# A change to a kernel

A Trainium2 kernel in raw Bass. Each change is traced through the code before it is run; then its result is given, and at the end why.

## The inputs

From the reference program:

~~~python
kernel_name = 'mk_conv_seq_d2_conv_nchw512_r4_034d18'
~~~

The reference program's inputs, by name, type and shape:

~~~text
x: float32 [32, 128, 32, 32]
L0_conv_W_theta: float32 [64, 128]
L0_conv_b_theta: float32 [64]
L0_conv_W_phi: float32 [64, 128]
L0_conv_b_phi: float32 [64]
L0_conv_W_fuse: float32 [128, 128]
L0_conv_b_fuse: float32 [128]
L1_conv_gn_w: float32 [128]
L1_conv_gn_b: float32 [128]
L1_conv_q_w: float32 [128, 128]
L1_conv_q_b: float32 [128]
L1_conv_k_w: float32 [128, 128]
L1_conv_k_b: float32 [128]
L1_conv_v_w: float32 [128, 128]
L1_conv_v_b: float32 [128]
L1_conv_p_w: float32 [128, 128]
L1_conv_p_b: float32 [128]
~~~

## The kernel

This version passes the check below. Parts that the changes do not touch are left out, as marked.

~~~python
from contextlib import ExitStack
from collections import namedtuple
from math import log
import concourse.bass as bass
from concourse import mybir
F32 = mybir.dt.float32
F32R = mybir.dt.float32r
F16 = mybir.dt.float16
ALU = mybir.AluOpType
ACT = mybir.ActivationFunctionType
AX = mybir.AxisListType
C = 128
D = 64
P = 128
HALF = 512
EPS = 1e-5
GROUPS = 32
SLOTS = 16
PHASE = 8
GROUP = 4
PV_LAG = 6
OUT_LAG = 10
Y_LAG = 2
TURNED = 3
COPIED = 0
LO_SLOTS = {0: 2, 4: 7, 8: 10, 12: 14}
PART = (0, 1, 0, 2, 1, 0, 1, 2) * 2
PARTS = 3
PAIRS = 3
E_SCALE = 32768.0
V_TOP = 16384.0
BOUND_MIN = 1e-20
NORM_MAX = 64.0
BOUNDS = {"pv": 1, "q": 2, "k": 3}
UNITS = {0: "gn1", 1: "gn2", 2: "v1", 4: "k0", 5: "k1", 6: "q0", 7: "q1", 8: "w0", 9: "w1", 10: "tp0", 12: "tp1",
         14: "mx", 15: "v0"}
STAGE = {"v1": 0, "k0": 1, "k1": 0, "q0": 1, "q1": 0, "w0": 1, "w1": 0, "v0": 1}
SPLIT_LAG = {"v1": 2, "k0": 1, "k1": 1, "q0": 1, "q1": 1, "w0": 1, "w1": 2, "v0": 1}
STAGES = 2
XR_SLOT = 0
XS_SLOT = 1
X_MAX_SLOT = 7
X_SLOT = 8
X_LO_SLOTS = (9, 11)
H_SLOT = 2
H_LO_SLOTS = (3, 4)
RES_SLOTS = (5, 12)
PHI_SLOTS = {11: "tp0", 13: "tp1"}
INS = ["x", "w_theta_t", "w_phi_t", "w_fuse_t", "q_w_t", "k_w_t", "p_w_t", "v_w", "vectors", "ident",
       "group_avg"]
B_TP, B_FUSE, B_Q, B_K, B_V, B_P, GN_W, GN_B = range(8)
It = namedtuple("It", "i like round")
def attention_pair(nc: bass.Bass, x, w_theta_t, w_phi_t, w_fuse_t, q_w_t, k_w_t, p_w_t, v_w, vectors,
                   ident_in, group_avg_in, y):
    NB, _, N = x.shape
    KB = N // P
    assert N == PHASE * P == 2 * HALF and NB >= 8
    def tile_at(g):
        i, s = divmod(g, SLOTS)
        return int(0 <= i < NB) if s < PHASE else int(1 <= i <= NB)
    def group_at(g):
        return int(g % GROUP == GROUP - 1 and tile_at(g))
    def crossed_at(g):
        return int(tile_at(g) and g % GROUP not in (TURNED, COPIED))
    def copied_at(g):
        return int(tile_at(g) and g % GROUP == COPIED)
    def turned_at(g):
        return int(tile_at(g) and g % GROUP == TURNED)
    def unit_at(g):
        i, s = divmod(g, SLOTS)
        name = UNITS.get(s)
        if name in ("tp0", "tp1", "v0", "mx"):
            return int(-1 <= i <= NB - 2)
        if name == "v1":
            return int(0 <= i < NB)
        return int(name is not None and 1 <= i <= NB)
    def kind_at(kinds):
        return lambda g: int(UNITS.get(g % SLOTS, "-")[0] in kinds and unit_at(g))
    tp_at, staged_at, mx_at = kind_at("t"), kind_at("qkvw"), kind_at("m")
    taken_at = kind_at("gtqkvw")
    def gn1_at(g):
        return int(UNITS.get(g % SLOTS) == "gn1" and unit_at(g))
    def h_at(g):
        i, s = divmod(g, SLOTS)
        return int(s == H_SLOT and 1 <= i <= NB)
    def x_at(g):
        i, s = divmod(g, SLOTS)
        return int(s == X_SLOT and -1 <= i <= NB - 2)
    def xr_at(g):
        i, s = divmod(g, SLOTS)
        return int(s == XR_SLOT and 0 <= i < NB)
    def out0_at(g):
        return int(group_at(g - OUT_LAG + 3) and (g - OUT_LAG) % SLOTS < PHASE)
    def out1_at(g):
        return int(group_at(g - OUT_LAG + 3) and (g - OUT_LAG) % SLOTS >= PHASE)
    def count(what, i, s):
        return sum(what(g) for g in range(-SLOTS, SLOTS * i + s))
    def value(at, it):
        now = at(it.like)
        if isinstance(it.i, int):
            return now
        return it.round * (at(it.like + 1) - now) + now
    def before(what, it, s):
        return value(lambda i: count(what, i, s), it)
    def here(what, it, s):
        return bool(what(SLOTS * it.like + s))
    def part(s):
        return PART[s % SLOTS]
    def part_before(i, s):
        g = SLOTS * i + s
        return next((p for p in range(g - 1, -1, -1) if tile_at(p) and part(p) == part(g)), None)
    def until_part_before(kind, it, s):
        return value(lambda i: count(kind, 0, (part_before(i, s) or 0) + 1), it)
    def same_pair(s):
        return lambda g: int(tile_at(g) and g % GROUP == s % GROUP)
    def same_group(s):
        return lambda g: int(group_at(g) and g // GROUP % 2 == s // GROUP % 2)
    def or_none(value):
        return max(value, 0) if isinstance(value, int) else value
    def et_free(it, s):
        return value(lambda i: count(group_at, i - 1, s - s % GROUP + GROUP), it)
    def iterations(eng, body, first):
        for i in range(first, 2):
            body(It(i, i, 0))
        with eng.Fori(0, NB - 3) as j:
            body(It(j + 2, 2, j))
        for i in range(NB - 1, NB + 2):
            body(It(i, i, 0))
    with ExitStack() as ctx:
        def sb(name, shape, dt=F32):
            return ctx.enter_context(nc.sbuf_tensor(name, shape, dt))
        def ps(name, shape):
            return ctx.enter_context(nc.psum_tensor(name, shape, F32))
        def sem(name):
            return ctx.enter_context(nc.semaphore(name))
# ... lines 136 to 138 left out
        vec_ready = sb("vec_ready", [C, 3])
# ... lines 140 to 155 left out
        h_hi, h_lo = sb("h_hi", [C, N], F16), sb("h_lo", [C, N], F16)
        theta2 = sb("theta2", [C, N], F32R)
        phi2 = sb("phi2", [C, 2, N], F32R)
        q_hi, q_lo = sb("q_hi", [C, N], F32R), sb("q_lo", [C, N], F32R)
        k_hi, k_lo = sb("k_hi", [C, N], F32R), sb("k_lo", [C, N], F32R)
        v_hi = [sb(f"v_hi{n}", [P, KB, C], F16) for n in range(2)]
        v_lo = [sb(f"v_lo{n}", [P, KB, C], F16) for n in range(2)]
        stage = sb("stage", [P, STAGES, HALF])
        e = sb("e", [P, N])
        e_copied = sb("e_copied", [P, N])
        neg_shifted, log_e = sb("neg_shifted", [P, 1]), sb("log_e", [P, 1])
        e_factors = sb("e_factors", [P, GROUP])
        pair = sb("pair", [P, PAIRS, 2, N], F16)
# ... lines 169 to 178 left out
        unscale = {n: sb(f"unscale_{n}", [P, 1]) for n in "qk"}
        rden_row = sb("rden_row", [P, 2, HALF])
        rden_dram = nc.dram_tensor("rden_dram", (2, P, GROUP), F32).ap()
# ... lines 182 to 186 left out
        m_ps = ps("m_ps", [C, HALF])
# ... lines 188 to 199 left out
        s_scores = sem("scores_ready")
# ... lines 201 to 205 left out
        s_copied_hi, s_copied = sem("copied_pair_hi_ready"), sem("copied_pair_ready")
        s_pair_t = [sem(f"pair_transposed{n}") for n in range(PAIRS)]
# ... lines 208 to 214 left out
        s_taken = sem("value_product_taken")
        s_x1 = sem("x1_ready")
        s_y = sem("y_ready")
        s_unit = sem("unit_ready")
        s_evac = sem("unit_taken_by_act")
        s_theta = sem("theta_hi_ready")
        s_tp = sem("theta_phi_ready")
        s_w_abs = sem("weights_abs_ready")
        s_gn_abs, s_h_bound, s_h_max = sem("gn_abs_ready"), sem("h_bound_ready"), sem("h_max_ready")
        s_h_part, s_h_scale, s_gn_scaled = sem("h_part_ready"), sem("h_scale_ready"), sem("gn_scaled_ready")
# ... lines 225 to 230 left out
        s_clamped = [sem(f"bound_clamped{n}") for n in range(4)]
        s_scale = [sem(f"value_scale_ready{n}") for n in range(4)]
        s_den = sem("den_scaled_ready")
        s_phi = sem("phi_twice")
        s_split_hi = sem("unit_split_hi")
        s_split = sem("unit_split")
        s_xhi = sem("x_hi_ready")
        s_xsplit = sem("x_split")
# ... lines 239 to 243 left out
        s_hhi = sem("h_hi_ready")
        s_h32 = sem("h_ready")
        s_carrier = sem("wait_carrier")
        s_h = sem("h_split")
        block = ctx.enter_context(nc.Block())
        LOADS0 = ((w_tp[:, 0:D], w_theta_t), (w_tp[:, D:C], w_phi_t), (vec[:, :], vectors), (w_f[:, :], w_fuse_t))
        LOADS = ((ident[:, :], ident_in), (p_t[:, :], p_w_t), (v_n[:, :], v_w), (w_q[:, :], q_w_t),
                 (w_k[:, :], k_w_t), (group_avg[:, :], group_avg_in))
        def bounds_ps(n):
            return s_ps[:, PARTS - 1, (n - 1) * C:n * C]
        SPLITS = (("tp", w_tp), ("f", w_f), ("q", w_q), ("k", w_k), ("pv", w_pv))
        @block.sync
        def _(sp):
# ... lines 257 to 261 left out
            def batch(t, b):
                return t[b] if isinstance(b, int) else t[bass.ds(b, 1)].rearrange("a c n -> c (a n)")
            def transposes(it, s):
                if here(crossed_at, it, s - 2):
                    move(it, s - 2, crossed_at, s_pair)
                for t in [t for t in LO_SLOTS if LO_SLOTS[t] == s - 1]:
                    move(it, t, copied_at, s_copied)
            def move(it, t, kind, ready):
                if not here(kind, it, t):
                    return
                r = t % GROUP
                sp.wait_ge(ready, before(kind, it, t) + 1)
                sp.sem_inc(s_carrier)
                sp.wait_ge(s_pv, et_free(it, t))
                sp.sem_inc(s_carrier)
                sp.dma_start_transpose(et[:, t // GROUP % 4, r, :, :],
                                       pair[:, r, :, :].rearrange("q a n -> q (a n)")).then_inc(s_pair_t[r], 16)
            def reciprocals_out(it, s):
                first = s - 6
                if not (first % GROUP == 0 and here(tile_at, it, first)):
                    return
                n, g = before(group_at, it, first), first // GROUP % 2
                sp.wait_ge(s_rden, n + 1)
                sp.sem_inc(s_carrier)
                sp.wait_ge(s_rden_row[g], 16 * before(same_group(first), it, first))
                sp.sem_inc(s_carrier)
                sp.dma_start(rden_dram[g], rden[:, g, :]).then_inc(s_rden_dram[g], 16)
            def reciprocals_in(it, s):
                first = s - 7
                if not (first % GROUP == 0 and here(tile_at, it, first)):
                    return
                n, g = before(group_at, it, first), first // GROUP % 2
                sp.wait_ge(s_rden_dram[g], 16 * before(same_group(first), it, first) + 16)
                sp.sem_inc(s_carrier)
                sp.wait_ge(s_taken, or_none(n - 1))
                sp.sem_inc(s_carrier)
                sp.dma_start(rden_row[:, g, :],
                             rden_dram[g].rearrange("q t -> (q t)").partition_broadcast(P)).then_inc(s_rden_row[g], 16)
            def image_loads(it, s):
                if s == XS_SLOT and here(x_at, it, X_SLOT) and it.like != -1:
                    sp.wait_ge(s_xsplit, 2 * before(x_at, it, 0))
                    sp.sem_inc(s_carrier)
                    sp.wait_ge(s_x_max, before(x_at, it, 0))
                    sp.sem_inc(s_carrier)
                    sp.wait_ge(s_xr, before(xr_at, it, XS_SLOT))
                    sp.sem_inc(s_carrier)
                    sp.dma_start(xs[:, :], batch(x, it.i + 1)).then_inc(s_xs, 16)
            def stores(it, s):
                out = s - Y_LAG - 1
                if not here(out1_at, it, out):
                    return
                half = (out - OUT_LAG + PHASE) // GROUP
                cols = slice(half * HALF, (half + 1) * HALF)
                sp.wait_ge(s_y, before(out1_at, it, out) + 1)
                sp.sem_inc(s_carrier)
                sp.dma_start(batch(y, it.i - 2)[:, cols], y_sb[:, cols]).then_inc(s_store[half], 16)
            def phi_copies(it, s):
                unit = next((u for u, name in UNITS.items() if name == PHI_SLOTS.get(s)), None)
                if unit is None or not here(tp_at, it, unit):
                    return
                half = int(UNITS[unit][-1])
                cols = slice(half * HALF, (half + 1) * HALF)
                sp.wait_ge(s_tp, before(tp_at, it, unit) + 1)
                sp.sem_inc(s_carrier)
                sp.dma_start(phi2[0:D, :, cols].bitcast(F32), phi2[D:C, :, cols].bitcast(F32)).then_inc(s_phi, 16)
            def body(it):
                for s in range(SLOTS):
                    reciprocals_in(it, s)
                    transposes(it, s)
                    reciprocals_out(it, s)
                    image_loads(it, s)
                    stores(it, s)
                    phi_copies(it, s)
            iterations(sp, body, first=-1)
            for half in range(2):
                sp.wait_ge(s_store[half], 16 * NB)
        @block.tensor
        def _(pe):
            pe.wait_ge(s_weights, 2)
            def product(out, terms, start=True, stop=True):
                for n, (lhs_t, rhs) in enumerate(terms):
                    mm = pe.matmul(out, lhs_t, rhs, start=start and n == 0, stop=stop and n == len(terms) - 1)
                return mm
            def scores(it, s, half):
                if not here(tile_at, it, s):
                    return
                if half == 0:
                    last = part_before(it.like, s)
                    if last is not None and copied_at(last):
                        pe.wait_ge(s_exp, until_part_before(tile_at, it, s))
                    if last is not None and crossed_at(last):
                        pe.wait_ge(s_pair, until_part_before(crossed_at, it, s))
                    if last is not None and turned_at(last):
                        pe.wait_ge(s_tlo, until_part_before(turned_at, it, s))
                    if s == 0:
                        pe.wait_ge(s_phi, 16 * before(tp_at, it, 0))
                    if s == PHASE:
                        pe.wait_ge(s_split, before(staged_at, it, 7))
                    if s == PHASE + GROUP:
                        pe.wait_ge(s_split, before(staged_at, it, 8))
                out = s_ps[:, part(s), half * HALF:(half + 1) * HALF]
                t = s % PHASE
                qs, ks = slice(t * P, (t + 1) * P), slice(half * HALF, (half + 1) * HALF)
# ... lines 365 to 369 left out
                if half == 1:
                    mm.then_inc(s_scores, 1)
            def transposes(it, s):
                t = s - 1
                if not here(turned_at, it, t):
                    return
                pe.wait_ge(s_exp, before(tile_at, it, t) + 1)
                for kb in range(KB):
                    mm = pe.transpose(s_ps[:, part(t), kb * P:(kb + 1) * P], e[:, kb * P:(kb + 1) * P], ident[:, :])
                mm.then_inc(s_tr, 1)
            def values(it, s):
                quarter = (s - PV_LAG) % GROUP
                first = s - PV_LAG - quarter
                if not here(tile_at, it, first):
                    return
                layer = int(first % SLOTS >= PHASE)
                if quarter == 0:
                    for r in range(PAIRS):
                        pe.wait_ge(s_pair_t[r], 16 * before(same_pair(r), it, first + GROUP))
                    pe.wait_ge(s_tlo, before(turned_at, it, first + GROUP))
                    if first % SLOTS == 0:
                        pe.wait_ge(s_split, before(staged_at, it, first + 3))
                    if first % SLOTS == PHASE:
                        pe.wait_ge(s_split, before(staged_at, it, first + 4))
                    pe.wait_ge(s_taken, before(group_at, it, first))
                g = first // GROUP % 4
                for kb in (2 * quarter, 2 * quarter + 1):
                    mm = product(o_ps[:, :], [(v_hi[layer][:, kb, :], et[:, g, :, kb, :]),
# ... lines 398 to 400 left out
                if quarter == 3:
                    mm.then_inc(s_pv, 1)
            def unit(it, s):
                if not here(unit_at, it, s):
                    return
                name = UNITS[s]
                pe.wait_ge(s_evac, before(taken_at, it, s))
                pe.wait_ge(s_tp, before(tp_at, it, s))
                pe.wait_ge(s_bound[0], before(mx_at, it, s))
                if name == "gn1":
                    pe.wait_ge(s_mv, before(gn1_at, it, s) + 1)
# ... lines 412 to 415 left out
                elif name == "mx":
                    pe.wait_ge(s_w_abs, 1)
                    pe.wait_ge(s_x_row, before(mx_at, it, s) + 1)
                    mm = pe.matmul(m_ps[:, 0:C], x_max_row[:, :], w_f_abs[:, :], start=True, stop=True)
                else:
                    half = int(name[-1])
                    if name[0] in "tv":
                        pe.wait_ge(s_xsplit, 2 * before(x_at, it, s) - 1 + half)
                        hi, lo, w = x_hi, x_lo, w_hl["tp" if name[0] == "t" else "f"]
                    else:
                        pe.wait_ge(s_h, 2 * before(h_at, it, s) - 1 + half)
                        hi, lo, w = h_hi, h_lo, w_hl[{"k": "k", "q": "q", "w": "pv"}[name[0]]]
                    if name[0] in "vw":
                        for b in range(GROUP):
                            px = slice((GROUP * half + b) * P, (GROUP * half + b + 1) * P)
                            mm = product(m_ps[:, b * C:(b + 1) * C], [(hi[:, px], w[:, 0, :]), (lo[:, px], w[:, 0, :]),
                                                                      (hi[:, px], w[:, 1, :])])
                    else:
                        px = slice(half * HALF, (half + 1) * HALF)
                        mm = product(m_ps[:, :], [(w[:, 0, :], hi[:, px]), (w[:, 0, :], lo[:, px]),
                                                  (w[:, 1, :], hi[:, px])])
                mm.then_inc(s_unit, 1)
            def body(it):
                for s in range(SLOTS):
                    scores(it, s, 0)
                    scores(it, s, 1)
                    unit(it, s)
                    transposes(it, s)
                    values(it, s)
# ... lines 445 to 459 left out
        def _(act):
# ... lines 461 to 467 left out
            def take_unit(it, s):
                if not here(taken_at, it, s):
                    return
                name = UNITS[s]
                act.wait_ge(s_unit, before(unit_at, it, s) + 1)
                if name == "gn1":
                    nc.scalar.activation(gmv[:, :], m_ps[:, 0:2], ACT.Copy).then_inc(s_evac, 1)
                    return
                if name == "gn2":
                    nc.scalar.activation(gvar[:, :], m_ps[:, 0:1], ACT.Identity,
                                         bias=gmv[:, 1:2]).then_inc(s_evac, 1)
                    return
                if name[0] == "t":
                    cols = slice(int(name[-1]) * HALF, (int(name[-1]) + 1) * HALF)
                    act.wait_ge(s_scores, before(tile_at, it, PHASE))
                    nc.scalar.activation(theta2[0:D, cols], m_ps[0:D, :], ACT.Identity,
                                         bias=vec_ready[0:D, 0:1]).then_inc(s_theta, 1)
                    nc.scalar.activation(phi2[D:C, 0, cols], m_ps[D:C, :], ACT.Identity,
                                         bias=vec_ready[D:C, 0:1]).then_inc(s_evac, 1)
                    return
                act.wait_ge(s_split, or_none(before(staged_at, it, s) + 1 - STAGES))
                to = stage[:, STAGE[name], :]
                if name[0] == "v":
                    act.wait_ge(s_scale[0], before(mx_at, it, s))
                    nc.scalar.activation(to, m_ps[:, :], ACT.Identity, scale=v_scale[0][:, 0:1]).then_inc(s_evac, 1)
                elif name[0] == "w":
                    nc.scalar.activation(to, m_ps[:, :], ACT.Copy, scale=1 / V_TOP).then_inc(s_evac, 1)
                else:
                    bias = vec_ready[:, 1:2] if name[0] == "q" else vec[:, B_K:B_K + 1]
                    nc.scalar.activation(to, m_ps[:, :], ACT.Identity, scale=unscale[name[0]][:, 0:1],
                                         bias=bias).then_inc(s_evac, 1)
            def inputs_hi(it, s):
                if here(h_at, it, s):
                    act.wait_ge(s_gn, before(h_at, it, s) + 1)
                    act.wait_ge(s_unit, before(unit_at, it, 0))
                    nc.scalar.activation(h_hi[:, :], x1[:, :], ACT.Identity, scale=gn_a[:, 0:1],
                                         bias=gn_b[:, 0:1]).then_inc(s_hhi, 1)
            def exponentials(it, s):
                t = s - 1
# ... lines 507 to 523 left out
            def turned_hi(it, s):
                t = s - 2
                if not here(turned_at, it, t):
                    return
                act.wait_ge(s_tr, before(turned_at, it, t) + 1)
                act.wait_ge(s_pv, et_free(it, t))
                nc.scalar.activation(et[:, t // GROUP % 4, TURNED, 0:KB, :],
                                     s_ps[:, part(t), :].rearrange("k (b q) -> k b q", b=KB), ACT.Copy,
                                     scale=E_SCALE).then_inc(s_thi, 1)
            def pair_hi(it, s):
                t = s - 1
                if not here(tile_at, it, t) or here(turned_at, it, t):
                    return
                n, r = before(tile_at, it, t), t % GROUP
                act.wait_ge(s_exp, n + 1)
                act.wait_ge(s_pair_t[r], 16 * before(same_pair(t), it, t))
                if here(copied_at, it, t):
                    nc.scalar.activation(pair[:, r, 0, :], e_copied[:, :], ACT.Copy).then_inc(s_copied_hi, 1)
                    return
                nc.scalar.activation(pair[:, r, 0, :], s_ps[:, part(t), :], ACT.Copy,
                                     scale=E_SCALE).then_inc(s_pair_hi, 1)
            def body(it):
                for s in range(SLOTS):
                    turned_hi(it, s)
                    exponentials(it, s)
                    pair_hi(it, s)
                    take_unit(it, s)
                    inputs_hi(it, s)
# ... lines 552 to 564 left out
        def _(dve):
            def split_weights(n):
                name, w = SPLITS[n]
                nc.vector.tensor_copy(w_hl[name][:, 0, :], w[:, :]).then_inc(s_whi, 1)
                dve.wait_ge(s_whi, n + 1)
                hi = w_hl[name][:, 0, :]
                nc.vector.tensor_tensor(w_hl[name][:, 1, :], w[:, :], hi if name in BOUNDS else hi.bitcast(F32),
                                        ALU.subtract).then_inc(s_weights, 1)
            def absolute(to, of, sem):
                nc.vector.scalar_tensor_tensor(out=to, in0=of, scalar=-1.0, in1=of, op0=ALU.mult,
                                               op1=ALU.max).then_inc(sem, 1)
            def largest_bound(layer, src):
                nc.vector.tensor_reduce(bound[layer][:, :], src, AX.X, ALU.max).then_inc(s_bound[layer], 1)
            def value_scale(layer, n):
                dve.wait_ge(s_bound[layer], n)
                nc.vector.tensor_scalar(clamped[layer][:, :], bound[layer][:, :], BOUND_MIN, 1 / V_TOP, ALU.max,
                                        ALU.mult).then_inc(s_clamped[layer], 1)
                dve.wait_ge(s_clamped[layer], n)
                dve.sem_inc(s_carrier)
                nc.vector.reciprocal(v_scale[layer][:, :], clamped[layer][:, :]).then_inc(s_scale[layer], 1)
# ... lines 585 to 603 left out
            def maxima(it, s):
                t = s - 1
                if not here(tile_at, it, t):
                    return
                dve.wait_ge(s_scores, before(tile_at, it, t) + 1)
                nc.vector.tensor_reduce(neg_max[:, t % 4:t % 4 + 1], s_ps[:, part(t), :], AX.X, ALU.max,
                                        negate=True).then_inc(s_max, 1)
            def take_lo(it, s):
                t = s - 2
                if not here(tile_at, it, t) or here(copied_at, it, t):
                    return
                r = t % GROUP
                if here(turned_at, it, t):
                    blocks = et[:, t // GROUP % 4, TURNED, :, :]
                    dve.wait_ge(s_thi, before(turned_at, it, t) + 1)
                    nc.vector.scalar_tensor_tensor(out=blocks[:, KB:2 * KB, :],
                                                   in0=s_ps[:, part(t), :].rearrange("k (b q) -> k b q", b=KB),
                                                   scalar=E_SCALE, in1=blocks[:, 0:KB, :],
                                                   op0=ALU.mult, op1=ALU.subtract).then_inc(s_tlo, 1)
                    return
                dve.wait_ge(s_pair_hi, before(crossed_at, it, t) + 1)
                nc.vector.scalar_tensor_tensor(out=pair[:, r, 1, :], in0=s_ps[:, part(t), :], scalar=E_SCALE,
                                               in1=pair[:, r, 0, :], op0=ALU.mult,
                                               op1=ALU.subtract).then_inc(s_pair, 1)
            def reciprocals(it, s):
                first = s - 6
                if not (first % GROUP == 0 and here(tile_at, it, first)):
                    return
                n, g = before(group_at, it, first), first // GROUP % 2
                layer = int(first % SLOTS >= PHASE)
                dve.wait_ge(s_exp, before(tile_at, it, first + GROUP))
                dve.wait_ge(s_scale[layer], 1 if layer else before(mx_at, it, first))
                nc.vector.scalar_tensor_tensor(out=den_scaled[:, :], in0=den[:, g, :], scalar=v_scale[layer][:, 0:1],
                                               in1=e_factors[:, :], op0=ALU.mult, op1=ALU.mult).then_inc(s_den, 1)
                dve.wait_ge(s_den, n + 1)
                dve.wait_ge(s_rden_dram[g], 16 * before(same_group(first), it, first))
                nc.vector.reciprocal(rden[:, g, :], den_scaled[:, :]).then_inc(s_rden, 1)
            def normalised(it, s):
                first = s - OUT_LAG
                half, g = first // GROUP % 2, first // GROUP % 2
                cols = slice(half * HALF, (half + 1) * HALF)
                if not (here(out0_at, it, s) or here(out1_at, it, s)):
                    return
                n = before(group_at, it, first)
                dve.wait_ge(s_pv, n + 1)
                dve.wait_ge(s_rden_row[g], 16 * before(same_group(first), it, first) + 16)
                if here(out0_at, it, s):
                    dve.wait_ge(s_h32, before(h_at, it, s))
                    dve.wait_ge(s_hhi, before(h_at, it, s))
                    dve.wait_ge(s_copy[half], before(h_at, it, s))
                else:
                    m = before(lambda g: out1_at(g) and (g - OUT_LAG) // GROUP % 2 == half, it, s)
                    dve.wait_ge(s_store[half], 16 * m)
                to = x1 if here(out0_at, it, s) else y_sb
                nc.vector.tensor_tensor(to[:, cols].rearrange("c (t q) -> c t q", t=GROUP),
                                        o_ps[:, :].rearrange("c (t q) -> c t q", t=GROUP),
                                        rden_row[:, g, :].rearrange("c (q t) -> c t q", t=GROUP),
                                        ALU.mult).then_inc(s_taken, 1)
            def statistics(it, s, half):
                if not (here(out0_at, it, s) and (s - OUT_LAG) // GROUP % 2 == half):
                    return
                n = before(out0_at, it, s)
                dve.wait_ge(s_x1, n + 1)
                nc.vector.bn_stats(stats[:, half, :], x1[:, half * HALF:(half + 1) * HALF]).then_inc(s_stats, 1)
                if half == 1:
                    dve.wait_ge(s_stats, n + 1)
                    dve.sem_inc(s_carrier)
                    nc.vector.bn_aggr(mean_var[:, :], stats[:, :, :].rearrange("p a b -> p (a b)")).then_inc(s_mv, 1)
            def x_maxima(it, s):
                if s != X_MAX_SLOT or not here(x_at, it, X_SLOT):
                    return
                n = before(x_at, it, s)
                dve.wait_ge(s_xs, 16 * (n + 1))
                dve.wait_ge(s_x_row, n)
                nc.vector.tensor_reduce(x_max[:, :], xs[:, :], AX.X, ALU.max,
                                        apply_absolute_value=True).then_inc(s_x_max, 1)
            def take_unit(it, s):
                s = s - 1
                if here(mx_at, it, s):
                    value_scale(0, before(mx_at, it, s) + 1)
                if here(tp_at, it, s):
                    cols = slice(int(UNITS[s][-1]) * HALF, (int(UNITS[s][-1]) + 1) * HALF)
                    dve.wait_ge(s_theta, before(tp_at, it, s) + 1)
                    nc.vector.scalar_tensor_tensor(out=theta2[D:C, cols], in0=m_ps[0:D, :],
                                                   scalar=vec_ready[0:D, 0:1], in1=theta2[0:D, cols].bitcast(F32),
                                                   op0=ALU.add, op1=ALU.subtract)
                    dve.wait_ge(s_evac, before(taken_at, it, s) + 1)
                    nc.vector.scalar_tensor_tensor(out=phi2[D:C, 1, cols], in0=m_ps[D:C, :],
                                                   scalar=vec_ready[D:C, 0:1], in1=phi2[D:C, 0, cols].bitcast(F32),
                                                   op0=ALU.add, op1=ALU.subtract).then_inc(s_tp, 1)
            def take_bounds(it, s):
                if here(mx_at, it, s - 1):
                    dve.wait_ge(s_unit, before(unit_at, it, s - 1) + 1)
                    largest_bound(0, m_ps[:, 0:C])
            def body(it):
                for s in range(SLOTS):
                    take_bounds(it, s)
                    maxima(it, s)
                    normalised(it, s)
                    take_lo(it, s)
                    take_unit(it, s)
                    reciprocals(it, s)
                    x_maxima(it, s)
                    statistics(it, s - 2, 0)
                    statistics(it, s - 1, 1)
            body(It(-1, -1, 0))
# ... lines 710 to 713 left out
            for m, (n, name, w) in enumerate(bounded):
                nc.vector.tensor_scalar(w[:, :], w[:, :], h_max[:, 0:1], 1.0, ALU.mult, ALU.mult).then_inc(s_rows, 1)
                dve.wait_ge(s_rows, m + 1)
                absolute(w_abs[name][:, :], w[:, :], s_w_abs)
# ... lines 718 to 732 left out
        def _(pool):
# ... lines 734 to 740 left out
            def scaled(*args):
                pool.sem_inc(s_carrier)
                return nc.gpsimd.tensor_scalar(*args)
            def rest(out, in_, hi, sem):
                nc.gpsimd.tensor_tensor(out, in_, hi, ALU.subtract).then_inc(sem, 1)
            def split_units(it, s):
                s = next((s - lag for lag in (1, 2) if SPLIT_LAG.get(UNITS.get((s - lag) % SLOTS)) == lag), None)
# ... lines 748 to 750 left out
                half, n = int(name[-1]), before(staged_at, it, s)
                src = stage[:, STAGE[name], :]
                pool.wait_ge(s_evac, before(taken_at, it, s) + 1)
                if name[0] in "qk":
                    pool.wait_ge(s_scores, before(tile_at, it, 0))
                    cols = slice(half * HALF, (half + 1) * HALF)
                    hi, lo = (t[:, cols] for t in ((q_hi, q_lo) if name[0] == "q" else (k_hi, k_lo)))
                    hi_read = hi.bitcast(F32)
                else:
                    layer = int(name[0] == "w")
                    used = 0 if layer else s - s % SLOTS + (PHASE if name == "v0" else -PHASE)
                    pool.wait_ge(s_pv, before(group_at, it, used))
                    blocks = slice(GROUP * half, GROUP * (half + 1))
                    hi, lo = (v[layer][:, blocks, :].rearrange("p b c -> p (b c)") for v in (v_hi, v_lo))
                    hi_read = hi
                scaled(hi, src, 1.0, 1.0, ALU.mult, ALU.mult).then_inc(s_split_hi, 1)
                pool.wait_ge(s_split_hi, n + 1)
                rest(lo, src, hi_read, s_split)
# ... lines 769 to 788 left out
            def inputs(it, s):
# ... lines 790 to 808 left out
                if s in X_LO_SLOTS and here(x_at, it, X_SLOT):
                    half = X_LO_SLOTS.index(s)
                    cols = slice(half * HALF, (half + 1) * HALF)
                    pool.wait_ge(s_xhi, before(x_at, it, s))
                    rest(x_lo[:, cols], xs[:, cols], x_hi[:, cols].bitcast(F32), s_xsplit)
            def copied_lo(it, s):
                for t in [t for t in LO_SLOTS if LO_SLOTS[t] == s]:
                    if here(copied_at, it, t):
                        pool.wait_ge(s_copied_hi, before(copied_at, it, t) + 1)
                        rest(pair[:, COPIED, 1, :], e_copied[:, :], pair[:, COPIED, 0, :], s_copied)
            def outputs(it, s):
                first = s - OUT_LAG
                half = first // GROUP % 2
                cols = slice(half * HALF, (half + 1) * HALF)
                if here(out0_at, it, s):
                    pool.wait_ge(s_taken, before(group_at, it, first) + 1)
                    pool.wait_ge(s_xr, before(xr_at, it, s))
                    nc.gpsimd.tensor_tensor(x1[:, cols], x1[:, cols], xr[:, cols], ALU.add).then_inc(s_x1, 1)
            def second_outputs(it, s):
                first = s - OUT_LAG
                half = first // GROUP % 2
                cols = slice(half * HALF, (half + 1) * HALF)
                if here(out1_at, it, s):
                    pool.wait_ge(s_taken, before(group_at, it, first) + 1)
                    m = before(lambda g: out1_at(g) and (g - OUT_LAG) // GROUP % 2 == half, it, s)
                    pool.wait_ge(s_copy[half], m + 1)
                    nc.gpsimd.tensor_tensor(y_sb[:, cols], y_sb[:, cols], x1_res[:, cols], ALU.add).then_inc(s_y, 1)
            def residuals(it, s):
                if here(xr_at, it, s):
                    pool.wait_ge(s_xs, 16 * before(x_at, it, s))
                    pool.wait_ge(s_x1, before(out0_at, it, s))
                    scaled(xr[:, :], xs[:, :], 1.0, vec[:, B_FUSE:B_FUSE + 1], ALU.mult, ALU.add).then_inc(s_xr, 1)
                if s in RES_SLOTS and here(h_at, it, H_SLOT):
                    half = RES_SLOTS.index(s)
                    cols = slice(half * HALF, (half + 1) * HALF)
                    pool.wait_ge(s_x1, before(out0_at, it, 0))
                    pool.wait_ge(s_y, before(out1_at, it, s))
                    scaled(x1_res[:, cols], x1[:, cols], 1.0, vec_ready[:, 2:3], ALU.mult,
                           ALU.add).then_inc(s_copy[half], 1)
            def body(it):
                for s in range(SLOTS):
                    group_norm(it, s)
                    outputs(it, s)
                    inputs(it, s)
                    split_units(it, s)
                    copied_lo(it, s)
                    second_outputs(it, s - Y_LAG)
                    residuals(it, s)
# ... lines 857 to 860 left out
def kernel(x, L0_conv_W_theta, L0_conv_b_theta, L0_conv_W_phi, L0_conv_b_phi, L0_conv_W_fuse, L0_conv_b_fuse,
# ... lines 862 to 883 left out
    args = [nc.dram_tensor(f"in_{n}", arrays[n].shape, F32, kind="ExternalInput").ap() for n in INS]
    out = nc.dram_tensor("out_y", (nb, c, hh * ww), F32, kind="ExternalOutput").ap()
# ... lines 886 to 889 left out
~~~

## The check

Each version is built for the chip and then run in the instruction-level simulator with its race detector on. The run must end, and the outputs must be finite and agree with the reference within bounds. A version can fail by a data race, a semaphore race, a deadlock, NaN or inf, wrong values, a read of memory that it has not written, or a refusal by the build. The simulator fills memory that was never written with NaN and refuses most reads of bytes that still belong to an earlier tile.

## Change 1, to the kernel above

~~~diff
--- before.py
+++ after.py
@@ -26,16 +26,16 @@
 LO_SLOTS = {0: 2, 4: 7, 8: 10, 12: 14}
 PART = (0, 1, 0, 2, 1, 0, 1, 2) * 2
 PARTS = 3
-PAIRS = 3
+PAIRS = 4
 E_SCALE = 32768.0
 V_TOP = 16384.0
 BOUND_MIN = 1e-20
 NORM_MAX = 64.0
 BOUNDS = {"pv": 1, "q": 2, "k": 3}
-UNITS = {0: "gn1", 1: "gn2", 2: "v1", 4: "k0", 5: "k1", 6: "q0", 7: "q1", 8: "w0", 9: "w1", 10: "tp0", 12: "tp1",
-         14: "mx", 15: "v0"}
-STAGE = {"v1": 0, "k0": 1, "k1": 0, "q0": 1, "q1": 0, "w0": 1, "w1": 0, "v0": 1}
-SPLIT_LAG = {"v1": 2, "k0": 1, "k1": 1, "q0": 1, "q1": 1, "w0": 1, "w1": 2, "v0": 1}
+UNITS = {0: "gn1", 1: "gn2", 2: "v1", 4: "k0", 5: "k1", 6: "q0", 7: "w0", 8: "q1", 9: "mx", 10: "tp0", 11: "w1",
+         12: "tp1", 14: "v0"}
+STAGE = {"v1": 0, "k0": 1, "k1": 0, "q0": 1, "w0": 0, "q1": 1, "tp0": 0, "w1": 1, "tp1": 0, "v0": 1}
+SPLIT_LAG = {"v1": 2, "k0": 1, "k1": 1, "q0": 1, "w0": 1, "q1": 1, "tp0": 1, "w1": 1, "tp1": 1, "v0": 1}
 STAGES = 2
 XR_SLOT = 0
 XS_SLOT = 1
@@ -45,7 +45,8 @@
 H_SLOT = 2
 H_LO_SLOTS = (3, 4)
 RES_SLOTS = (5, 12)
-PHI_SLOTS = {11: "tp0", 13: "tp1"}
+TP_COPY_SLOTS = {12: "tp0", 14: "tp1"}
+TP_COPIES = 4
 INS = ["x", "w_theta_t", "w_phi_t", "w_fuse_t", "q_w_t", "k_w_t", "p_w_t", "v_w", "vectors", "ident",
        "group_avg"]
 B_TP, B_FUSE, B_Q, B_K, B_V, B_P, GN_W, GN_B = range(8)
@@ -76,7 +77,7 @@
         return int(name is not None and 1 <= i <= NB)
     def kind_at(kinds):
         return lambda g: int(UNITS.get(g % SLOTS, "-")[0] in kinds and unit_at(g))
-    tp_at, staged_at, mx_at = kind_at("t"), kind_at("qkvw"), kind_at("m")
+    tp_at, staged_at, mx_at = kind_at("t"), kind_at("qkvwt"), kind_at("m")
     taken_at = kind_at("gtqkvw")
     def gn1_at(g):
         return int(UNITS.get(g % SLOTS) == "gn1" and unit_at(g))
@@ -111,8 +112,16 @@
         return next((p for p in range(g - 1, -1, -1) if tile_at(p) and part(p) == part(g)), None)
     def until_part_before(kind, it, s):
         return value(lambda i: count(kind, 0, (part_before(i, s) or 0) + 1), it)
+    def until_stage_before(it, s):
+        def last(i):
+            g = SLOTS * i + s
+            return next((p for p in range(g - 1, -SLOTS - 1, -1)
+                         if staged_at(p) and STAGE[UNITS[p % SLOTS]] == STAGE[UNITS[s]]), -SLOTS - 1)
+        return value(lambda i: count(staged_at, 0, last(i) + 1), it)
+    def place(s):
+        return PAIRS - 1 if s % GROUP == COPIED and s // GROUP % 2 else s % GROUP
     def same_pair(s):
-        return lambda g: int(tile_at(g) and g % GROUP == s % GROUP)
+        return lambda g: int(tile_at(g) and g % GROUP != TURNED and place(g) == place(s))
     def same_group(s):
         return lambda g: int(group_at(g) and g // GROUP % 2 == s // GROUP % 2)
     def or_none(value):
@@ -156,6 +165,7 @@
         h_hi, h_lo = sb("h_hi", [C, N], F16), sb("h_lo", [C, N], F16)
         theta2 = sb("theta2", [C, N], F32R)
         phi2 = sb("phi2", [C, 2, N], F32R)
+        tp_hl = [sb(f"tp_hl{n}", [C, 2, HALF], F32R) for n in range(2)]
         q_hi, q_lo = sb("q_hi", [C, N], F32R), sb("q_lo", [C, N], F32R)
         k_hi, k_lo = sb("k_hi", [C, N], F32R), sb("k_lo", [C, N], F32R)
         v_hi = [sb(f"v_hi{n}", [P, KB, C], F16) for n in range(2)]
@@ -217,8 +227,6 @@
         s_y = sem("y_ready")
         s_unit = sem("unit_ready")
         s_evac = sem("unit_taken_by_act")
-        s_theta = sem("theta_hi_ready")
-        s_tp = sem("theta_phi_ready")
         s_w_abs = sem("weights_abs_ready")
         s_gn_abs, s_h_bound, s_h_max = sem("gn_abs_ready"), sem("h_bound_ready"), sem("h_max_ready")
         s_h_part, s_h_scale, s_gn_scaled = sem("h_part_ready"), sem("h_scale_ready"), sem("gn_scaled_ready")
@@ -231,7 +239,7 @@
         s_clamped = [sem(f"bound_clamped{n}") for n in range(4)]
         s_scale = [sem(f"value_scale_ready{n}") for n in range(4)]
         s_den = sem("den_scaled_ready")
-        s_phi = sem("phi_twice")
+        s_tp_copy = [sem(f"theta_phi_copied{n}") for n in range(2)]
         s_split_hi = sem("unit_split_hi")
         s_split = sem("unit_split")
         s_xhi = sem("x_hi_ready")
@@ -275,7 +283,8 @@
                 sp.wait_ge(s_pv, et_free(it, t))
                 sp.sem_inc(s_carrier)
                 sp.dma_start_transpose(et[:, t // GROUP % 4, r, :, :],
-                                       pair[:, r, :, :].rearrange("q a n -> q (a n)")).then_inc(s_pair_t[r], 16)
+                                       pair[:, place(t), :, :].rearrange("q a n -> q (a n)")).then_inc(
+                                           s_pair_t[place(t)], 16)
             def reciprocals_out(it, s):
                 first = s - 6
                 if not (first % GROUP == 0 and here(tile_at, it, first)):
@@ -315,15 +324,21 @@
                 sp.wait_ge(s_y, before(out1_at, it, out) + 1)
                 sp.sem_inc(s_carrier)
                 sp.dma_start(batch(y, it.i - 2)[:, cols], y_sb[:, cols]).then_inc(s_store[half], 16)
-            def phi_copies(it, s):
-                unit = next((u for u, name in UNITS.items() if name == PHI_SLOTS.get(s)), None)
+            def tp_copies(it, s):
+                unit = next((u for u, name in UNITS.items() if name == TP_COPY_SLOTS.get(s)), None)
                 if unit is None or not here(tp_at, it, unit):
                     return
                 half = int(UNITS[unit][-1])
                 cols = slice(half * HALF, (half + 1) * HALF)
-                sp.wait_ge(s_tp, before(tp_at, it, unit) + 1)
+                sp.wait_ge(s_split, before(staged_at, it, unit) + 1)
                 sp.sem_inc(s_carrier)
-                sp.dma_start(phi2[0:D, :, cols].bitcast(F32), phi2[D:C, :, cols].bitcast(F32)).then_inc(s_phi, 16)
+                sp.wait_ge(s_scores, before(tile_at, it, PHASE))
+                sp.sem_inc(s_carrier)
+                theta_hl, phi_hl = (tp_hl[half][rows, :, :].bitcast(F32) for rows in (slice(0, D), slice(D, C)))
+                sp.dma_start(phi2[0:D, :, cols].bitcast(F32), phi_hl).then_inc(s_tp_copy[half], 16)
+                sp.dma_start(phi2[D:C, :, cols].bitcast(F32), phi_hl).then_inc(s_tp_copy[half], 16)
+                sp.dma_start(theta2[0:D, cols].bitcast(F32), theta_hl[:, 0, :]).then_inc(s_tp_copy[half], 16)
+                sp.dma_start(theta2[D:C, cols].bitcast(F32), theta_hl[:, 1, :]).then_inc(s_tp_copy[half], 16)
             def body(it):
                 for s in range(SLOTS):
                     reciprocals_in(it, s)
@@ -331,7 +346,7 @@
                     reciprocals_out(it, s)
                     image_loads(it, s)
                     stores(it, s)
-                    phi_copies(it, s)
+                    tp_copies(it, s)
             iterations(sp, body, first=-1)
             for half in range(2):
                 sp.wait_ge(s_store[half], 16 * NB)
@@ -354,11 +369,12 @@
                     if last is not None and turned_at(last):
                         pe.wait_ge(s_tlo, until_part_before(turned_at, it, s))
                     if s == 0:
-                        pe.wait_ge(s_phi, 16 * before(tp_at, it, 0))
+                        for n in range(2):
+                            pe.wait_ge(s_tp_copy[n], 16 * TP_COPIES * before(mx_at, it, 0))
                     if s == PHASE:
                         pe.wait_ge(s_split, before(staged_at, it, 7))
                     if s == PHASE + GROUP:
-                        pe.wait_ge(s_split, before(staged_at, it, 8))
+                        pe.wait_ge(s_split, before(staged_at, it, 9))
                 out = s_ps[:, part(s), half * HALF:(half + 1) * HALF]
                 t = s % PHASE
                 qs, ks = slice(t * P, (t + 1) * P), slice(half * HALF, (half + 1) * HALF)
@@ -384,14 +400,19 @@
                     return
                 layer = int(first % SLOTS >= PHASE)
                 if quarter == 0:
-                    for r in range(PAIRS):
-                        pe.wait_ge(s_pair_t[r], 16 * before(same_pair(r), it, first + GROUP))
+                    for t in range(first, first + TURNED):
+                        pe.wait_ge(s_pair_t[place(t)], 16 * before(same_pair(t), it, first + GROUP))
                     pe.wait_ge(s_tlo, before(turned_at, it, first + GROUP))
+                    if first % SLOTS == 0:
+                        pe.wait_ge(s_split, before(staged_at, it, first))
+                    if first % SLOTS == PHASE:
+                        pe.wait_ge(s_split, before(staged_at, it, first))
+                    pe.wait_ge(s_taken, before(group_at, it, first))
+                if quarter == 2:
                     if first % SLOTS == 0:
                         pe.wait_ge(s_split, before(staged_at, it, first + 3))
                     if first % SLOTS == PHASE:
                         pe.wait_ge(s_split, before(staged_at, it, first + 4))
-                    pe.wait_ge(s_taken, before(group_at, it, first))
                 g = first // GROUP % 4
                 for kb in (2 * quarter, 2 * quarter + 1):
                     mm = product(o_ps[:, :], [(v_hi[layer][:, kb, :], et[:, g, :, kb, :]),
@@ -405,7 +426,6 @@
                     return
                 name = UNITS[s]
                 pe.wait_ge(s_evac, before(taken_at, it, s))
-                pe.wait_ge(s_tp, before(tp_at, it, s))
                 pe.wait_ge(s_bound[0], before(mx_at, it, s))
                 if name == "gn1":
                     pe.wait_ge(s_mv, before(gn1_at, it, s) + 1)
@@ -420,20 +440,25 @@
                 else:
                     half = int(name[-1])
                     if name[0] in "tv":
-                        pe.wait_ge(s_xsplit, 2 * before(x_at, it, s) - 1 + half)
+                        hi_sem, hi_value = s_xhi, before(x_at, it, s)
+                        lo_sem, lo_value = s_xsplit, 2 * before(x_at, it, s) - 1 + half
                         hi, lo, w = x_hi, x_lo, w_hl["tp" if name[0] == "t" else "f"]
                     else:
-                        pe.wait_ge(s_h, 2 * before(h_at, it, s) - 1 + half)
+                        hi_sem, hi_value = s_hhi, before(h_at, it, s)
+                        lo_sem, lo_value = s_h, 2 * before(h_at, it, s) - 1 + half
                         hi, lo, w = h_hi, h_lo, w_hl[{"k": "k", "q": "q", "w": "pv"}[name[0]]]
+                    pe.wait_ge(hi_sem, hi_value)
                     if name[0] in "vw":
+                        pe.wait_ge(lo_sem, lo_value)
                         for b in range(GROUP):
                             px = slice((GROUP * half + b) * P, (GROUP * half + b + 1) * P)
                             mm = product(m_ps[:, b * C:(b + 1) * C], [(hi[:, px], w[:, 0, :]), (lo[:, px], w[:, 0, :]),
                                                                       (hi[:, px], w[:, 1, :])])
                     else:
                         px = slice(half * HALF, (half + 1) * HALF)
-                        mm = product(m_ps[:, :], [(w[:, 0, :], hi[:, px]), (w[:, 0, :], lo[:, px]),
-                                                  (w[:, 1, :], hi[:, px])])
+                        product(m_ps[:, :], [(w[:, 0, :], hi[:, px]), (w[:, 1, :], hi[:, px])], stop=False)
+                        pe.wait_ge(lo_sem, lo_value)
+                        mm = product(m_ps[:, :], [(w[:, 0, :], lo[:, px])], start=False)
                 mm.then_inc(s_unit, 1)
             def body(it):
                 for s in range(SLOTS):
@@ -477,19 +502,13 @@
                     nc.scalar.activation(gvar[:, :], m_ps[:, 0:1], ACT.Identity,
                                          bias=gmv[:, 1:2]).then_inc(s_evac, 1)
                     return
-                if name[0] == "t":
-                    cols = slice(int(name[-1]) * HALF, (int(name[-1]) + 1) * HALF)
-                    act.wait_ge(s_scores, before(tile_at, it, PHASE))
-                    nc.scalar.activation(theta2[0:D, cols], m_ps[0:D, :], ACT.Identity,
-                                         bias=vec_ready[0:D, 0:1]).then_inc(s_theta, 1)
-                    nc.scalar.activation(phi2[D:C, 0, cols], m_ps[D:C, :], ACT.Identity,
-                                         bias=vec_ready[D:C, 0:1]).then_inc(s_evac, 1)
-                    return
-                act.wait_ge(s_split, or_none(before(staged_at, it, s) + 1 - STAGES))
+                act.wait_ge(s_split, until_stage_before(it, s))
                 to = stage[:, STAGE[name], :]
                 if name[0] == "v":
                     act.wait_ge(s_scale[0], before(mx_at, it, s))
                     nc.scalar.activation(to, m_ps[:, :], ACT.Identity, scale=v_scale[0][:, 0:1]).then_inc(s_evac, 1)
+                elif name[0] == "t":
+                    nc.scalar.activation(to, m_ps[:, :], ACT.Identity, bias=vec_ready[:, 0:1]).then_inc(s_evac, 1)
                 elif name[0] == "w":
                     nc.scalar.activation(to, m_ps[:, :], ACT.Copy, scale=1 / V_TOP).then_inc(s_evac, 1)
                 else:
@@ -534,7 +553,7 @@
                 t = s - 1
                 if not here(tile_at, it, t) or here(turned_at, it, t):
                     return
-                n, r = before(tile_at, it, t), t % GROUP
+                n, r = before(tile_at, it, t), place(t)
                 act.wait_ge(s_exp, n + 1)
                 act.wait_ge(s_pair_t[r], 16 * before(same_pair(t), it, t))
                 if here(copied_at, it, t):
@@ -677,20 +696,10 @@
                 dve.wait_ge(s_x_row, n)
                 nc.vector.tensor_reduce(x_max[:, :], xs[:, :], AX.X, ALU.max,
                                         apply_absolute_value=True).then_inc(s_x_max, 1)
-            def take_unit(it, s):
+            def bound_to_scale(it, s):
                 s = s - 1
                 if here(mx_at, it, s):
                     value_scale(0, before(mx_at, it, s) + 1)
-                if here(tp_at, it, s):
-                    cols = slice(int(UNITS[s][-1]) * HALF, (int(UNITS[s][-1]) + 1) * HALF)
-                    dve.wait_ge(s_theta, before(tp_at, it, s) + 1)
-                    nc.vector.scalar_tensor_tensor(out=theta2[D:C, cols], in0=m_ps[0:D, :],
-                                                   scalar=vec_ready[0:D, 0:1], in1=theta2[0:D, cols].bitcast(F32),
-                                                   op0=ALU.add, op1=ALU.subtract)
-                    dve.wait_ge(s_evac, before(taken_at, it, s) + 1)
-                    nc.vector.scalar_tensor_tensor(out=phi2[D:C, 1, cols], in0=m_ps[D:C, :],
-                                                   scalar=vec_ready[D:C, 0:1], in1=phi2[D:C, 0, cols].bitcast(F32),
-                                                   op0=ALU.add, op1=ALU.subtract).then_inc(s_tp, 1)
             def take_bounds(it, s):
                 if here(mx_at, it, s - 1):
                     dve.wait_ge(s_unit, before(unit_at, it, s - 1) + 1)
@@ -701,8 +710,8 @@
                     maxima(it, s)
                     normalised(it, s)
                     take_lo(it, s)
-                    take_unit(it, s)
                     reciprocals(it, s)
+                    bound_to_scale(it, s)
                     x_maxima(it, s)
                     statistics(it, s - 2, 0)
                     statistics(it, s - 1, 1)
@@ -751,7 +760,11 @@
                 half, n = int(name[-1]), before(staged_at, it, s)
                 src = stage[:, STAGE[name], :]
                 pool.wait_ge(s_evac, before(taken_at, it, s) + 1)
-                if name[0] in "qk":
+                if name[0] == "t":
+                    pool.wait_ge(s_tp_copy[half], 16 * TP_COPIES * or_none(before(mx_at, it, s) - 1))
+                    hi, lo = tp_hl[half][:, 0, :], tp_hl[half][:, 1, :]
+                    hi_read = hi.bitcast(F32)
+                elif name[0] in "qk":
                     pool.wait_ge(s_scores, before(tile_at, it, 0))
                     cols = slice(half * HALF, (half + 1) * HALF)
                     hi, lo = (t[:, cols] for t in ((q_hi, q_lo) if name[0] == "q" else (k_hi, k_lo)))
@@ -815,7 +828,7 @@
                 for t in [t for t in LO_SLOTS if LO_SLOTS[t] == s]:
                     if here(copied_at, it, t):
                         pool.wait_ge(s_copied_hi, before(copied_at, it, t) + 1)
-                        rest(pair[:, COPIED, 1, :], e_copied[:, :], pair[:, COPIED, 0, :], s_copied)
+                        rest(pair[:, place(t), 1, :], e_copied[:, :], pair[:, place(t), 0, :], s_copied)
             def outputs(it, s):
                 first = s - OUT_LAG
                 half = first // GROUP % 2
~~~

### Trace

Step 1. Inventory of the diff.
- PAIRS 3→4: `pair` grows by 4 KiB per partition, and `s_pair_t` gets a fourth semaphore.
- UNITS: slots are now q0 6, w0 7, q1 8, mx 9, tp0 10, w1 11, tp1 12, v0 14. STAGE and SPLIT_LAG now include tp.
- `staged_at` counts t units.
- New helpers `until_stage_before` and `place`; `same_pair` changes.
- New `tp_hl` (8 KiB) and `s_tp_copy[2]`; `s_theta`, `s_tp` and `s_phi` are gone.
- SP: transposes use `place(t)`; four copies fill theta2 and phi2.
- - PE: waits change at slots 0 and 12, in `values` and in `unit`; the q/k/tp product is split in two calls.
- ACT: tp goes to `stage`, with a new stage wait.
- DVE: tp work is removed, and `bound_to_scale` runs after `reciprocals`.
- Pool: tp split, and `place` in `copied_lo`.

Step 2. Stage buffers. Steady order by slot: v1 0, k0 1, k1 0, q0 1, w0 0, q1 1, tp0 0, w1 1, tp1 0, v0 1. The prologue is irregular: i=-1 has tp0 (0), tp1 (0), v0 (1). Does ACT overwrite stage 0 early there? `until_stage_before` for tp1 finds p=-6 (tp0); the count through -6 is 1, so it waits for tp0's split. For tp0 at i=-1, nothing is found, last=-17, count 0. At i=0 v1 finds tp1 (p=-4), value 2. At i=NB-1, without tp, the next k0 of i=NB (stage 1) finds w1. The search uses real units, so gaps do no harm. In the Fori both counts advance by ten per trip for i=2..NB-2, so the linear form holds.

Step 3. Split slots from SPLIT_LAG: v1→4, k0→5, k1→6, q0→7, w0→8, q1→9, tp0→11, w1→12, tp1→13, v0→15. There is one per slot, in the staged order, so `s_split` counts in that order. Three lines of split_units are left out.

Step 4. PE waits on splits. Slot 8 needs q half 0 and all of k: `before(staged_at, it, 7)` covers k0, k1, q0. Slot 12 needs q1: the bound 9 covers slot 8. For values, first=0 quarters 0 and 1 read blocks 0..3 (v0, previous slot 14), and the count before slot 0 includes it. Quarters 2 and 3 read blocks 4..7, and count 3 includes v1. For first=8, quarter 0 runs at slot 14 and count 8 includes w0. Quarter 2 runs at slot 0 of the next trip with first=-8; the wait uses -4, i.e. slots through 11, so w1 is exactly included. All four needs are met.

Step 5. Overwrite of V. v0 is now split at slot 15 of its own trip: s=14 gives used=8, so both layer 0 groups (slots 3 and 7) must be in `s_pv`; PE finishes them at slots 9 and 13. v1 gets used=-8, the same groups one trip back. w0 and w1 use 0, all the previous trip's groups. Readers are finished before each write.

Step 6. Value scale. mx moves from 14 to 9, while layer 0's second group takes its reciprocal at s=10. Does the new image's scale reach it? In DVE's body `reciprocals` precedes `bound_to_scale`; its read of `v_scale[0]` issues first, and `dve.wait_ge(s_den, n + 1)` proves it complete. Its wait counts mx before slot 4, the old image's. ACT's v1 read in the same trip is ahead of mx through `pe.wait_ge(s_evac, before(taken_at, it, s))`, and DVE waits on mx by `s_unit`. v0 at 14 waits for the new scale with `before(mx_at, it, 14)`. No mixed image is possible.

Step 7. m_ps. The DVE reads that `s_tp` guarded are gone; ACT alone reads tp and increments `s_evac`. After mx, tp0 waits `s_bound[0]` counting slot 9, so DVE's reduction is over before PE writes. That also keeps two engines off the bank, a collision the Trainium skill's PSUM page says the hardware neither arbitrates nor stalls.

Step 8. Split product. The first call has start on its first matmul and stop=False; the last has start=False, stop=True. No other matmul on m_ps lies between, so the written bits stay set and it accumulates. The terms are the same three. hi is guarded by `s_xhi`/`s_hhi`, with counts including slots 8 and 2; lo by the wait before the third term. tp1 needs x_lo half 1, pool slot 11, value 2n.

Step 9. tp_hl. At i=-1, pool's wait is 64·(1-1)=0; at i=0 it is 64; middle trip i adds one per trip. SP waits for `s_split` through its own unit, and the pool waited on `s_split_hi` before the lo write, so both halves are complete. SP also waits for scores before slot 8: layer 0 tiles have finished with theta2 and phi2. Rows: theta hi goes to 0:D, theta lo to D:C, phi hi/lo to both halves, as the removed code left them. Shapes [64,2,512] and [64,512] match, and F32 equals F32 by bitcast, so there is no cast on the hardware queue.

Step 10. Can four copies on one semaphore satisfy a wait partway? Each adds 16 and consumers wait for multiples of 64, the full sum. The next round's copies follow a tp split whose pool wait already saw 64·k, so they cannot fill an earlier deficit. PE at slot 0, i=0 waits for 64 on both halves; mx counts NB images, tp the same. This closes the warning on shared semaphores in the Trainium skill's DMA page.

Step 11. Places. Copied tiles alternate: t=0, 8 use 0; t=4, 12 use 3; crossed tiles keep 1 and 2. Turned tiles are excluded from `same_pair`, although place gives 3 for them. Writer (ACT), lo writer (pool), SP source and semaphore all use `place(t)`; DVE's `take_lo` uses r=1,2 where place equals r. `values` waits for each of the three places through first+4.

Step 12. Cycle check. SP slot 12 needs pool slot 11, which needs ACT slot 10, which needs mx at PE 9. Pool slot 10 waits for `s_taken`, fed by PE slot 9 and SP slot 7. PE slot 12 needs pool 9 and 11. v0 at ACT 14 needs pool 12. Every edge points backwards in slot. The mx wait on `s_x_row` depends on pool lines in inputs that are left out; DVE feeds it at slot 7. A row maximum produced later than slot 10 would be trouble, but nothing printed shows that.

Step 13. Space: growth is 12 KiB; the visible large tensors (et 64, pair 16, phi2 8, q/k 16, V 8 and the rest) come to well under 208 KiB. Some declarations are left out.

Step 14. Weighing: no printed access lacks an order. The riskiest new one is the copy into theta2/phi2 while layer 0 scores may still read them; `sp.wait_ge(s_scores, before(tile_at, it, PHASE))` closes it. The remaining doubt is mx five slots earlier against unseen pool lines. The forecast is that the version passes.

Verdict before the run: it passes the check (chance of passing: 82 in 100).

### Result

The version passed the check. It also gave the right result on a Trainium2 chip.

## Why change 1 passed

A near version failed with a data race:

~~~text
RaceCondition: Single-core race (core 0)
WRITE(stage) without proper synchronization with prior op READ(stage) which is Pool instruction #16, but this WRITE is only synchronized with Pool instructions through #14.
Prior Instruction I-3695 :  PL TensorTensor wait:S[unit_split_hi]>=1 out=[dt.float32r@tp_hl0_set+512:[[1024, 128], [1, 512]]] in=[dt.float32@stage_set:[[1024, 128], [1, 512]], dt.float32@tp_hl0_set:[[1024, 128], [1, 512]]] op=AluOpType.subtract  update:S[unit_split]++1
[cut]
~~~

From that version to this one:

~~~diff
--- before.py
+++ after.py
@@ -113,4 +113,10 @@
     def until_part_before(kind, it, s):
         return value(lambda i: count(kind, 0, (part_before(i, s) or 0) + 1), it)
+    def until_stage_before(it, s):
+        def last(i):
+            g = SLOTS * i + s
+            return next((p for p in range(g - 1, -SLOTS - 1, -1)
+                         if staged_at(p) and STAGE[UNITS[p % SLOTS]] == STAGE[UNITS[s]]), -SLOTS - 1)
+        return value(lambda i: count(staged_at, 0, last(i) + 1), it)
     def place(s):
         return PAIRS - 1 if s % GROUP == COPIED and s // GROUP % 2 else s % GROUP
@@ -497,5 +503,5 @@
                                          bias=gmv[:, 1:2]).then_inc(s_evac, 1)
                     return
-                act.wait_ge(s_split, or_none(before(staged_at, it, s) + 1 - STAGES))
+                act.wait_ge(s_split, until_stage_before(it, s))
                 to = stage[:, STAGE[name], :]
                 if name[0] == "v":
@@ -705,6 +711,6 @@
                     normalised(it, s)
                     take_lo(it, s)
+                    reciprocals(it, s)
                     bound_to_scale(it, s)
-                    reciprocals(it, s)
                     x_maxima(it, s)
                     statistics(it, s - 2, 0)
~~~

The riskiest place is reuse of `stage` where units are missing. At i=-1 only `tp0`, `tp1` and `v0` are staged, in buffers 0, 0 and 1, so `tp1` overwrites the buffer `tp0` has just used.

The near version waited for `before(staged_at, it, s) + 1 - STAGES`. For this `tp1` that is 1 + 1 - 2 = 0, which orders nothing against Pool's split of `tp0`. The message shows that split's second read: the output is `tp_hl0_set`, the wait is `unit_split_hi` >= 1, and the update is `unit_split`. The overwriting WRITE is not named; likely it is `tp1`'s ACT activation. That ACT write is synchronized with Pool only through #14, and the read is #16.

The count assumed that successive staged units alternate between two buffers. That held in the passing kernel: `t` units were not staged, and at each end the present units still alternated.

`until_stage_before` finds the last real unit with the same `STAGE`, here p=-6, and returns 1. At i=0, `tp0` follows `v1`, also in buffer 0: the old formula gives 4 + 1 - 2 = 3, one short of the count that includes `v1`'s split (that case is not run separately).

The rule comes from the code and the message: a reused buffer's overwrite must be ordered after the split of its previous occupant.

The trace in hindsight. Step 2 decided it: its values 0, 1 and 2 for `tp0`, `tp1` and the next `v1` recount correctly, and it names the exact reuse that raced in the near version. Step 14 ranks the theta2/phi2 copy as riskier, but Step 2 had closed the stage risk.

Step 12 is false in "Every edge points backwards in slot". ACT's `take_unit` waits for `before(unit_at, it, s) + 1`, the PE unit of the same slot, and Pool's `outputs` at 10 needs DVE's `normalised` at 10. These same-slot edges follow a fixed order, and the run ended.

Steps 3 and 12 rested partly on left-out lines, as did the `et` size and space total in Step 13. The pass settles, for this build, the doubts over space and the earlier `mx`.

To carry over. When new units join a rotation of shared buffers, list the units present in the prologue and the last trips, and check that each overwrite's wait counts the split of the previous unit in that same buffer. Unless another wait already orders the overwrite, a fixed lag of the buffer count is enough only while consecutive units really alternate.
